# A change to a kernel

A Trainium2 kernel in raw Bass. Each change is traced through the code before it is run; then its result is given, and at the end why.

## The inputs

The reference program's inputs, by name, type and shape:

~~~text
x: float32 [128, 64, 128]
adj: float32 [64, 64]
L0_gnn_w1_loop: float32 [128, 128]
L0_gnn_w1_neigh: float32 [128, 128]
L0_gnn_b1: float32 [128]
L0_gnn_w2_loop: float32 [128, 128]
L0_gnn_w2_neigh: float32 [128, 128]
L0_gnn_b2: float32 [128]
L0_ffn_gate_w: float32 [128, 8]
L0_ffn_gate_b: float32 [8]
L0_ffn_W1: float32 [8, 128, 256]
L0_ffn_b1: float32 [8, 256]
L0_ffn_W2: float32 [8, 256, 128]
L0_ffn_b2: float32 [8, 128]
L1_gnn_W1: float32 [128, 128]
L1_gnn_b1: float32 [128]
L1_gnn_W2: float32 [128, 128]
L1_gnn_b2: float32 [128]
L1_ffn_Wr: float32 [128, 8]
L1_ffn_br: float32 [8]
L1_ffn_W1: float32 [8, 128, 256]
L1_ffn_b1: float32 [8, 256]
L1_ffn_W2: float32 [8, 256, 128]
L1_ffn_b2: float32 [8, 128]
L1_ffn_gamma: float32 [128]
L1_ffn_beta: float32 [128]
~~~

## The kernel

This version passes the check below. Parts that the changes do not touch are left out, as marked.

~~~python
from contextlib import ExitStack
import numpy as np
import concourse.bass as bass
from concourse import mybir
F32 = mybir.dt.float32
BF16 = mybir.dt.bfloat16
ALU = mybir.AluOpType
ACT = mybir.ActivationFunctionType
ET = mybir.EngineType
AX_X = mybir.AxisListType.X
P = 128
GRAPHS, NODES, D = 128, 64, 128
TOKENS = GRAPHS * NODES
BLOCKS = 4
TILE = BLOCKS * P
TILES = TOKENS // TILE
PAIRS = TILES // 2
EXPERTS, HIDDEN = 8, 256
CHUNKS = HIDDEN // P
LN_EPS = 1e-5
CAPACITY = float(-(-TOKENS * 5 // 4 // EXPERTS))
GRAPHS_PER_TILE = TILE // NODES
STEPS = NODES
STEPS_PER_PAIR = STEPS // PAIRS
SECTIONS = 16
ROUNDS = 6
SPAN_LO, SPAN = -0.01, 2.04
TINY_B2 = 1e-36
BIG = 1e18
DEFLATION = 8 * 2.0 ** -24
GROUP = 4
GROUPS = 2 * GRAPHS // GROUP + EXPERTS
RING = 4
AHEAD = 2
SLOTS = GROUPS * GROUP
GCOLS = GROUP * NODES
assert GROUPS % RING == 0 and GRAPHS // GROUP <= GROUPS
CONSTS = {}
# ... lines 39 to 44 left out
    CONSTS[_name] = (_at, _at + _n)
    _at += _n
KEPT = CONSTS["spread"][0]
N_CONSTS = _at
# ... lines 49 to 51 left out
    def put(name, value):
        a, b = CONSTS[name]
        t[:, a:b] = np.asarray(value, np.float32).reshape(P, b - a)
# ... lines 55 to 74 left out
    put("number", p)
    put("starts", np.broadcast_to(GROUP * np.arange(GROUPS + AHEAD), (P, GROUPS + AHEAD)))
    put("spread", np.broadcast_to(((p[:, None] % 32 == e[None, :]) & (p[:, None] < 96))[:, :, None],
                                  (P, EXPERTS, P)))
    return t
ORDER_A = [(n, int(i)) for n, i in (item.split(":") for item in """
row:0 T1:0 h1:0 T1:1 cT1:0 G1:0 sq:0 cT1:1 h2:0 G1:1 cG1:0 rA:0 fold:0 fcopy:0 x1a:0 cG1:1 turn:0
M1:0 exp:0 tcopy:0 x1a:1 stat1:0 row:1 relu1:0 M1:1 h1:1 rB:0 sq:1 h2:1 B1:0 relu1:1 rB:1 fold:1
fcopy:1 ctok:0 turn:1 B1:1 G2:0 ctok:1 tcopy:1 rB:2 row:2 cG2:0 G2:1 h1:2 M2:0 cG2:1 stat1:1 sq:2
h2:2 M2:1 relu2:0 rB:3 aggr1:0 fold:2 fcopy:2 aggr1:1 relu2:1 turn:2 B2:0 tcopy:2 std1:0 x1b:0 row:3
std1:1 B2:1 h1:3 x1b:1 sq:3 h2:3 stat2:0 fold:3 fcopy:3 turn:3 tcopy:3 stat2:1 row:4 h1:4 aggr2:0
sq:4 h2:4 std2:0 aggr2:1 fold:4 fcopy:4 inv2:0 turn:4 std2:1 tcopy:4 apply2:0 inv2:1 row:5 h1:5 T2:0
sq:5 apply2:1 h2:5 rB:4 fold:5 fcopy:5 cT2:0 turn:5 tcopy:5 row:6 gT:0 h1:6 T2:1 cg:0 logit:0 inv1:0
inv1:1 sq:6 apply1:0 h2:6 fold:6 fcopy:6 apply1:1 turn:6 tcopy:6 row:7 h1:7 cT2:1 logit:1 sq:7 h2:7
fold:7 fcopy:7 turn:7 tcopy:7""".split())]
FRONT = ("stat1", "aggr1", "std1", "inv1", "apply1")
ROUTE = ("rA", "exp", "rB", "gT", "cg")
def walk_a(engine, item, begin=lambda where, it: None):
    def body(it, front, route, first):
        for name, i in ORDER_A:
            if name in FRONT:
                if front:
                    item(name, i, it + 1, False)
            elif name in ROUTE:
                if route:
                    item(name, i, it - 1, False)
            else:
                item(name, i, it, first)
    begin("before", 0)
    for name, i in ORDER_A:
        if name in FRONT:
            item(name, i, 0, True)
    begin("first", 0)
    body(0, True, False, True)
    with engine.Fori(1, PAIRS - 1) as it:
        begin("loop", it)
        body(it, True, True, False)
    begin("last", 0)
    body(PAIRS - 1, False, True, False)
    begin("after", 0)
    for name, i in ORDER_A:
        if name in ROUTE:
            item(name, i, PAIRS - 1, False)
UNITS = [(u, e) for u in (0, 1) for e in range(EXPERTS)]
ROWS_PER_UNIT = NODES // len(UNITS)
def build(nc, x, adj, a0, b0, a1, b1, consts, out):
    ctx = ExitStack()
    with ctx:
        def sb(name, shape, dt=F32):
            return ctx.enter_context(nc.sbuf_tensor(name, shape, dt))
        def sem(name):
            return ctx.enter_context(nc.semaphore(name))
        X = sb("X", [P, TOKENS // P, D])
        XT = sb("XT", [P, TOKENS + GCOLS])
# ... lines 129 to 144 left out
        C = sb("C", [P, KEPT])
# ... lines 146 to 150 left out
        lapl = sb("lapl", [P, P])
        red = sb("red", [P, 3, NODES])
        A, AH_Q = red[:, 0, :], red[:, 1:3, :]
        H = sb("H", [P, P])
        vrow = sb("vrow", [P, NODES + 1])
        hs_ = sb("hs_", [P, 24])
        diag = sb("diag", [P, NODES])
        offd = sb("offd", [P, NODES])
# ... lines 159 to 177 left out
        split = sb("split", [P, 2 * BLOCKS, 96], BF16)
        V = sb("V", [P, 14, NODES])
# ... lines 180 to 192 left out
        bank = [ctx.enter_context(nc.psum_tensor(f"bank{i}", [P, TILE], F32)) for i in range(8)]
        def const(name):
            a, b = CONSTS[name]
            return C[:, a:b]
        ident = const("ident")
        ones = const("ones")
        xd = x.rearrange("(k g) n d -> (g n) k d", g=P // NODES)
        od = out.rearrange("(k g) n d -> (g n) k d", g=P // NODES)
        s = {n: sem(n) for n in (
            "loaded", "x_in", "cleared", "adj_in", "spread_in",
            "prep_pe", "prep_act", "prep_dve", "dve0", "dve1", "dve2", "dve3", "dveA_before", "dveA_first", "dveA_loop", "dveA_last", "dveA_after", "dveB", "dveC", "dveE_first", "dveE_loop", "dveE_last", "phase", "var", "r_exp", "x3",
            "stat1", "aggr1", "std1", "inv1", "apply1", "T1", "G1", "cT1", "cG1", "M1", "relu1", "B1",
            "ctok", "G2", "cG2", "M2", "relu2", "B2", "x1a", "x1b", "stat2", "aggr2", "std2", "inv2",
            "apply2", "T2", "cT2", "logit", "rA", "exp", "rB", "gT", "cg", "row", "h1", "sq", "h2", "fold",
            "fcopy", "turn", "tcopy", "kept_T", "weights", "lo_in", "lo_set",
            "up", "wide_ps", "act", "scaled", "down", "y_sb", "y_ps", "x2", "lo_ps",
            "bias", "started", "x_group", "w_group", "up1", "act1", "scaled1", "down1", "added", "beta1",
            "e_in", "e_T", "e_stat", "e_std", "e_inv", "e_norm", "e_done", "stored0", "stored1",
            "v_pe", "v_dve", "v_act",
            "c_norm", "c_std", "c_stat", "c_agg", "c_aggsb", "c_h", "c_hT", "c_o", "c_osb", "c_y", "c_x3",
            "c_xT", "c_xTsb", "c_sum",
            "r_pe", "r_act", "r_dve")}
        block = ctx.enter_context(nc.Block())
        def numbers(engine, table, at, count, largest):
            return nc.values_load_multi_w_load_instructions(
                table[0:1, bass.ds(at, count)], engines=(engine,), min_val=0, max_val=largest,
                skip_runtime_bounds_check_because="the table is clamped to this range")[1]
        def group_x(i):
            return work[8 + i // 2][:, (i % 2) * GCOLS:(i % 2 + 1) * GCOLS]
        def halves(tile):
            return tile[:, 0:GCOLS], tile[:, GCOLS:2 * GCOLS]
        def tile3(ap):
            return ap.rearrange("p (k d) -> p k d", d=D)
        LOADS = 21
        @block.sync
        def _(sp):
            L = s["loaded"]
            sp.dma_start(C[:], consts[:, 0:KEPT]).then_inc(L, 16)
            sp.wait_ge(s["cleared"], 1)
            sp.dma_start(adjB[0:NODES, 0:NODES], adj).then_inc(s["adj_in"], 16)
            sp.dma_start(adjB[NODES:P, NODES:P], adj).then_inc(s["adj_in"], 16)
            for i, w in enumerate(a0[k] for k in ("w1_loop", "w1_neigh", "w2_loop", "w2_neigh")):
                sp.dma_start(gw[:, i, :], w).then_inc(L, 16)
            for i in range(2):
                sp.dma_start(gw[:, 4 + i, :], a1[("W1", "W2")[i]]).then_inc(L, 16)
            for i, b in enumerate((a0["b1"], a0["b2"], a1["b1"])):
                sp.dma_start(gb[:, i:i + 1], b.rearrange("(p a) -> p a", a=1)).then_inc(L, 16)
            sp.dma_start(X[:, 0:BLOCKS, :], xd[:, 0:BLOCKS, :]).then_inc(s["x_in"], 16)
            sp.dma_start(gate_w[:, 0, :], b0["gate_w"]).then_inc(L, 16)
            sp.dma_start(gate_w[:, 1, :], b1["Wr"]).then_inc(L, 16)
            at = 0
            for v in (a1["b2"], b1["gamma"], b1["beta"], b0["gate_b"], b1["br"]):
                n = v.shape[0]
                sp.dma_start(wide[:, at:at + n],
                             v.rearrange("(a n) -> a n", a=1).broadcast_to([P, n])).then_inc(L, 16)
                at += n
            for t in range(1, TILES):
                sp.dma_start(X[:, t * BLOCKS:(t + 1) * BLOCKS, :],
                             xd[:, t * BLOCKS:(t + 1) * BLOCKS, :]).then_inc(s["x_in"], 16)
            for g in range(3):
                sp.dma_start(b0raw[32 * g:32 * g + EXPERTS, 0, :], b0["b2"]).then_inc(L, 16)
            sp.dma_start(b1b[:], b1["b2"]).then_inc(L, 16)
            sp.dma_start(flag[:].rearrange("p k i -> p (k i)"),
                         consts[:, KEPT:N_CONSTS]).then_inc(s["spread_in"], 16)
            with sp.Fori(0, PAIRS // 2) as it:
                for half in (0, 1):
                    for u in (0, 1):
                        t = 4 * it + 2 * half + u
                        sp.wait_ge(s["e_done"], t + 1)
                        sp.dma_start(od[:, bass.ds(t * BLOCKS, BLOCKS), :],
                                     tile3(work[2 * half + u][:])).then_inc(s[f"stored{half}"], 16)
            for half in (0, 1):
                sp.wait_ge(s[f"stored{half}"], 16 * TILES // 2)
        @block.gpsimd
        def _(pool):
            nc.gpsimd.memset(adjB[:], 0.0)
            nc.gpsimd.memset(red[:], 0.0)
            nc.gpsimd.memset(H[:], 0.0)
            nc.gpsimd.memset(vrow[:], 0.0)
            nc.gpsimd.memset(V[:], 0.0)
            nc.gpsimd.memset(XT[:, TOKENS:TOKENS + GCOLS], 0.0)
            nc.gpsimd.memset(total_T[:, TOKENS:TOKENS + GCOLS], 0.0)
            nc.gpsimd.memset(b0raw[:], 0.0)
            nc.gpsimd.memset(split[:], 0.0).then_inc(s["cleared"], 1)
            for wa, wb, ba, src in ((W0a, W0b, b0a, b0),
                                    (W1[:, :, 0:HIDDEN], W1[:, :, HIDDEN:2 * HIDDEN]
                                     .rearrange("p e (c d) -> p c e d", d=D), b1a, b1)):
                pool.dma_start(wa, src["W1"].rearrange("e d f -> d e f")).then_inc(s["weights"], 16)
                for c in range(CHUNKS):
                    pool.dma_start(wb[:, c], src["W2"][:, c * P:(c + 1) * P, :].rearrange("e p d -> p e d")) \
                        .then_inc(s["weights"], 16)
                    with nc.allow_non_contiguous_dma("a bias by hidden feature"):
                        pool.dma_start(ba[:, c], src["b1"][:, c * P:(c + 1) * P].rearrange("e p -> p e")) \
                            .then_inc(s["weights"], 16)
            with pool.Fori(0, PAIRS) as it:
                for u in (0, 1):
                    pool.wait_ge(s["cT2"], 2 * it + u + 1)
                    nc.gpsimd.tensor_copy(XT[:, bass.ds((2 * it + u) * TILE, TILE)], work[2 + u][:]) \
                        .then_inc(s["kept_T"], 1)
            pool.wait_ge(s["phase"], 3 * 5)
            beta = wide[:, 2 * D:3 * D]
            with pool.Fori(0, TILES) as t:
                for k in range(BLOCKS):
                    last = nc.gpsimd.tensor_tensor(X[:, bass.ds(t * BLOCKS + k, 1), :],
                                                   X[:, bass.ds(t * BLOCKS + k, 1), :],
                                                   beta.rearrange("p (a d) -> p a d", a=1), ALU.add)
                last.then_inc(s["beta1"], 1)
            pool.wait_ge(s["phase"], 3 * 6)
            def gather(it):
                for i in range(RING):
                    n = it * RING + i
                    graphs = numbers(ET.Pool, slot_graph, n * GROUP, GROUP, GRAPHS + GROUP - 1)
                    if type(n) is not int:
                        pool.wait_ge(s["up1"], n - RING + 1)
                    for g, graph in enumerate(graphs):
                        last = nc.gpsimd.tensor_copy(group_x(i)[:, g * NODES:(g + 1) * NODES],
                                                     XT[:, bass.ds(graph * NODES, NODES)])
                    last.then_inc(s["x_group"], 1)
            gather(0)
            with pool.Fori(1, GROUPS // RING) as it:
                gather(it)
        T, G, HB = bank[0:2], bank[2:4], bank[4:6]
        M, E = bank[6], bank[7]
        def end_phase(eng, n):
            eng.drain().then_inc(s["phase"], 1)
            eng.wait_ge(s["phase"], 3 * n)
        @block.tensor
        def _(pe):
            def mm(o, l, r, start=True, stop=True):
                return nc.tensor.matmul(o, l, r, start=start, stop=stop)
            def transposes(dst, src):
                for k in range(BLOCKS):
                    last = nc.tensor.transpose(dst[:, k * P:(k + 1) * P], src[:, k * P:(k + 1) * P], ident)
                return last
            pe.wait_ge(s["loaded"], 16 * LOADS)
            pe.wait_ge(s["adj_in"], 32)
            nc.tensor.transpose(T[0][:, 0:P], adjB[:], ident).then_inc(s["prep_pe"], 1)
            pe.wait_ge(s["prep_dve"], 2)
            mm(T[1][:, 0:P], ones, work[0][:, 0:P]).then_inc(s["prep_pe"], 1)
            pe.wait_ge(s["prep_dve"], 3)
            end_phase(pe, 1)
            def item(name, i, p, first):
                n = 2 * p + i + 1
                step = p * STEPS_PER_PAIR + i
                if name == "T1":
                    pe.wait_ge(s["apply1"], n)
                    transposes(T[i], work[i]).then_inc(s["T1"], 1)
                elif name == "G1":
                    for k in range(BLOCKS):
                        last = mm(G[i][:, k * P:(k + 1) * P], work[i][:, k * P:(k + 1) * P], adjT[:])
                    last.then_inc(s["G1"], 1)
                elif name == "M1":
                    pe.wait_ge(s["cT1"], n)
                    pe.wait_ge(s["cG1"], n)
                    if not first:
                        pe.wait_ge(s["cg"], p)
                    mm(HB[i][:], gw[:, 0, :], work[2 + i][:], stop=False)
                    mm(HB[i][:], gw[:, 1, :], work[4 + i][:], start=False).then_inc(s["M1"], 1)
                elif name == "B1":
                    pe.wait_ge(s["relu1"], n)
                    transposes(T[i], work[6 + i]).then_inc(s["B1"], 1)
                elif name == "G2":
                    pe.wait_ge(s["ctok"], n)
                    for k in range(BLOCKS):
                        last = mm(G[i][:, k * P:(k + 1) * P], work[8 + i][:, k * P:(k + 1) * P], adjT[:])
                    last.then_inc(s["G2"], 1)
                elif name == "M2":
                    pe.wait_ge(s["cG2"], n)
                    mm(HB[i][:], gw[:, 2, :], work[6 + i][:], stop=False)
                    mm(HB[i][:], gw[:, 3, :], work[4 + i][:], start=False).then_inc(s["M2"], 1)
                elif name == "B2":
                    pe.wait_ge(s["relu2"], n)
                    transposes(T[i], work[8 + i]).then_inc(s["B2"], 1)
                elif name == "T2":
                    pe.wait_ge(s["apply2"], n)
                    transposes(T[i], work[10 + i]).then_inc(s["T2"], 1)
                elif name == "logit":
                    pe.wait_ge(s["cT2"], n)
                    if not first:
                        pe.wait_ge(s["rA"], p)
                    for k in range(BLOCKS):
                        c = (i * BLOCKS + k) * EXPERTS
                        last = mm(M[:, c:c + EXPERTS], work[2 + i][:, k * P:(k + 1) * P], gate_w[:, 0, :])
                    last.then_inc(s["logit"], 1)
                elif name == "gT":
                    pe.wait_ge(s["rB"], p + 1)
                    if type(p) is int:
                        pe.wait_ge(s["relu2"], 2 * PAIRS)
                    else:
                        pe.wait_ge(s["relu2"], 2 * p + 4)
                    for v in (0, 1):
                        for k in range(BLOCKS):
                            last = nc.tensor.transpose(HB[v][:].bitcast(BF16)[0:96, k * P:(k + 1) * P],
                                                       split[:, v * BLOCKS + k, :], identb[:])
                    last.then_inc(s["gT"], 1)
                elif name == "row":
                    pe.wait_ge(s["tcopy"], step + 1)
                    mm(E[:, 0:NODES], const("first_row"), A).then_inc(s["row"], 1)
                elif name == "fold":
                    pe.wait_ge(s["h2"], step + 1)
                    mm(E[:, NODES:2 * NODES], red[:, 0:2, :], H[:, 0:NODES]).then_inc(s["fold"], 1)
                elif name == "turn":
                    pe.wait_ge(s["fcopy"], step + 1)
                    mm(E[:, 2 * NODES:4 * NODES], H[:], AH_Q).then_inc(s["turn"], 1)
            walk_a(pe, item)
            end_phase(pe, 2)
            def experts(it, Wa, Wb, bias, q, multisect):
                n0 = it * len(UNITS)
                if multisect:
                    pe.wait_ge(s["lo_set"], it + 1)
                    pe.wait_ge(s[q["x2"]], 2 * it + 1)
                    mm(bank[5][:, 0:1], const("twice"), lo[:, 0:1]).then_inc(s["lo_ps"], 1)
                def down(k):
                    u, e = UNITS[k]
                    pe.wait_ge(s[q["scaled"]], n0 + k + 1)
                    for c in range(CHUNKS):
                        last = mm(bank[6 + u][:], Wb[:, c, e, :], work[4 + 2 * (k % 2) + c][:],
                                  start=False, stop=(e == EXPERTS - 1 and c == CHUNKS - 1))
                    if e == EXPERTS - 1:
                        last.then_inc(s[q["down"]], 1)
                def turn(u):
                    pe.wait_ge(s[q["y_sb"]], 2 * it + u + 1)
                    if multisect:
                        pe.wait_ge(s["lo_in"], it + 1)
                    pe.wait_ge(s[q["x2"]], 2 * it + u + 1)
                    transposes(bank[5], work[8 + u]).then_inc(s[q["y_ps"]], 1)
# ... lines 419 to 435 left out
            QB = dict(up="up", act="act", scaled="scaled", down="down", y_sb="y_sb", y_ps="y_ps", x2="x2",
                      wide=True)
            QD = dict(up="up1", act="act1", scaled="scaled1", down="down1", y_sb="y_sb1", y_ps="y_ps1",
                      x2="x3", wide=False)
            def token_bias(it, u):
                for i in range(3):
                    mm(bank[6 + u][:], b0b[:, i, :], gates3[:, bass.ds((2 * it + u) * TILE, TILE)],
                       start=(i == 0), stop=False)
            pe.wait_ge(s["kept_T"], TILES)
            pe.wait_ge(s["weights"], 16 * 2 * (1 + 2 * CHUNKS))
            with pe.Fori(0, ROUNDS + 1) as it:
                experts(it, W0a, W0b, token_bias, QB, True)
            experts(ROUNDS + 1, W0a, W0b, token_bias, QB, False)
            end_phase(pe, 3)
            N = NODES
            q = s["v_pe"]
            def after(n):
                pe.wait_ge(s["v_dve"], n)
            after(1)
            mm(bank[0][:, 0:2 * N], const("upper_half"), V[:, 0:2, :]).then_inc(q, 1)
            mm(bank[1][:, 0:1], ident[:, N - 1:N].broadcast_to([P, P]), probe[:, SECTIONS // 2:SECTIONS // 2 + 1]) \
                .then_inc(q, 1)
            after(3)
            mm(bank[2][0:N, 0:N], V[0:N, 2, :], ident[0:N, 0:N]).then_inc(q, 1)
            after(4)
            mm(bank[3][0:N, 0:N], red[0:N, 2, :], V[0:N, 3, :]).then_inc(q, 1)
            after(5)
            mm(bank[0][0:N, 0:N], lapl[0:N, 0:N], V[0:N, 4, :]).then_inc(q, 1)
            mm(bank[1][0:N, 0:N], V[0:N, 4, :], V[0:N, 4, :]).then_inc(q, 1)
            mm(bank[4][0:N, 0:N], V[0:N, 4, :], ident[0:N, 0:N]).then_inc(q, 1)
            after(6)
            mm(bank[2][0:N, 0:N], V[0:N, 4, :], V[0:N, 5, :]).then_inc(q, 1)
# ... lines 468 to 471 left out
            after(9)
            mm(bank[1][:, 0:P], const("twice")[0:N, :], V[0:N, 9:11, :]).then_inc(q, 1)
            after(10)
            nc.tensor.transpose(bank[2][:, 0:P], adjB[:], ident).then_inc(q, 1)
            end_phase(pe, 4)
            with pe.Fori(0, PAIRS) as it:
# ... lines 478 to 525 left out
            def up(n, i):
                pe.wait_ge(s["x_group"], n + 1)
                pe.wait_ge(s["w_group"], n + 1)
                if type(n) is not int or n >= 2:
                    pe.wait_ge(s["act1"], n - 1)
                for c in range(CHUNKS):
                    last = mm(halves(bank[i % 2])[c], ring[:, i, c * P:(c + 1) * P], group_x(i))
                last.then_inc(s["up1"], 1)
            def down(n, i):
                pe.wait_ge(s["scaled1"], n + 1)
                if type(n) is not int or n >= 2:
                    pe.wait_ge(s["added"], n - 1)
                for c in range(CHUNKS):
                    last = mm(bank[2 + i % 2][:, 0:GCOLS], ring[:, i, HIDDEN + c * P:HIDDEN + (c + 1) * P],
                              halves(work[2 + i % 2])[c], start=(c == 0), stop=(c == CHUNKS - 1))
                last.then_inc(s["down1"], 1)
            def groups(it, first):
                for i in range(RING):
                    n = it * RING + i
                    up(n, i)
                    if i or not first:
                        down(n - 1, (i - 1) % RING)
# ... lines 548 to 552 left out
            def rows(it, first):
                for half in (0, 1):
                    for u in (0, 1):
                        t = 4 * it + 2 * half + u
                        if not first:
                            pe.wait_ge(s["e_norm"], 2 * it + half - 1)
                        pe.wait_ge(s["e_in"], t + 1)
                        transposes(bank[4 + 2 * half + u], work[8 + 2 * half + u]).then_inc(s["e_T"], 1)
# ... lines 561 to 564 left out
        def _(act):
            def copy(o, i):
                return nc.scalar.activation(o, i, ACT.Copy)
# ... lines 568 to 573 left out
            def item(name, i, p, first):
                n = 2 * p + i + 1
                step = p * STEPS_PER_PAIR + i
                if name in ("std1", "std2"):
                    k = int(name[-1]) - 1
                    act.wait_ge(s["aggr" + name[-1]], n)
                    nc.scalar.activation(sdA[:, k, i, :], mvA[:, k, i, :, 1], ACT.Sqrt, bias=eps) \
                        .then_inc(s[name], 1)
                elif name in ("apply1", "apply2"):
                    k = int(name[-1]) - 1
                    act.wait_ge(s["inv" + name[-1]], n)
                    if k == 0 and not first:
                        act.wait_ge(s["x1a"], n - 2)
                        act.wait_ge(s["G1"], n - 2)
                    for b in range(BLOCKS):
                        last = nc.scalar.activation(work[10 * k + i][:, b * P:(b + 1) * P],
                                                    X[:, bass.ds((2 * p + i) * BLOCKS + b, 1), :],
                                                    ACT.Identity, scale=invA[:, k, i, 0, b:b + 1],
                                                    bias=invA[:, k, i, 1, b:b + 1])
                    last.then_inc(s[name], 1)
                elif name == "cT1":
                    act.wait_ge(s["T1"], n)
                    if not first:
                        act.wait_ge(s["kept_T"], n - 2)
                    copy(work[2 + i][:], T[i][:]).then_inc(s["cT1"], 1)
                elif name in ("cG1", "cG2"):
                    act.wait_ge(s[name[1:]], n)
                    copy(work[4 + i][:], G[i][:]).then_inc(s[name], 1)
                elif name == "relu1":
                    act.wait_ge(s["M1"], n)
                    nc.scalar.activation(work[6 + i][:], HB[i][:], ACT.Relu, bias=gb[:, 0:1]) \
                        .then_inc(s["relu1"], 1)
                elif name == "ctok":
                    act.wait_ge(s["B1"], n)
                    copy(work[8 + i][:], T[i][:]).then_inc(s["ctok"], 1)
                elif name == "relu2":
                    act.wait_ge(s["M2"], n)
                    nc.scalar.activation(work[8 + i][:], HB[i][:], ACT.Relu, bias=gb[:, 1:2]) \
                        .then_inc(s["relu2"], 1)
                elif name == "cT2":
                    act.wait_ge(s["T2"], n)
                    copy(work[2 + i][:], T[i][:]).then_inc(s["cT2"], 1)
                elif name == "exp":
                    act.wait_ge(s["rA"], p + 1)
                    nc.scalar.activation(rt[:, 1, :], rt[:, 0, :], ACT.Exp).then_inc(s["exp"], 1)
                elif name == "cg":
                    act.wait_ge(s["gT"], p + 1)
                    for v in (0, 1):
                        last = copy(gates3[:, bass.ds((2 * p + v) * TILE, TILE)],
                                    HB[v][:].bitcast(BF16)[0:96, 0:TILE])
                    last.then_inc(s["cg"], 1)
                elif name == "sq":
                    act.wait_ge(s["h1"], step + 1)
                    nc.scalar.activation(hs_[:, 7:8], hs_[:, 2:3], ACT.Sqrt).then_inc(s["sq"], 1)
                elif name == "fcopy":
                    act.wait_ge(s["fold"], step + 1)
                    copy(red[:, 1, :], E[:, NODES:2 * NODES]).then_inc(s["fcopy"], 1)
            walk_a(act, item)
            end_phase(act, 2)
# ... lines 633 to 646 left out
            def leave(it, u, q):
                act.wait_ge(s[q["down"]], 2 * it + u + 1)
                copy(work[8 + u][:], bank[6 + u][:]).then_inc(s[q["y_sb"]], 1)
            QB = dict(up="up", act="act", scaled="scaled", down="down", y_sb="y_sb", wide=True)
            QD = dict(up="up1", act="act1", scaled="scaled1", down="down1", y_sb="y_sb1", wide=False)
# ... lines 652 to 657 left out
            with act.Fori(0, PAIRS) as it:
                for what in ("agg", "hid", "xT"):
                    for u in (0, 1):
# ... lines 661 to 671 left out
                        else:
# ... lines 673 to 675 left out
                            act.wait_ge(s["c_xT"], n)
                            copy(XT[:, bass.ds((2 * it + u) * TILE, TILE)], HB[u][:]).then_inc(s["c_xTsb"], 1)
            end_phase(act, 5)
            for k, (o, i) in enumerate(((2, 1), (6, 5), (11, 10))):
                act.wait_ge(s["r_exp"], k + 1)
                nc.scalar.activation(rd[:, o, :], rd[:, i, :], ACT.Exp).then_inc(s["r_act"], 1)
            end_phase(act, 6)
            def weights(expert, i):
                copy(ring[:, i, :].unsqueeze(1), W1[:, bass.ds(expert, 1), :]).then_inc(s["w_group"], 1)
            def groups(it, first):
                for i in range(RING):
# ... lines 687 to 704 left out
            def fixed_place(h, half):
                for u in (0, 1):
                    copy(work[8 + 2 * half + u][:], total_T[:, bass.ds((2 * h + u) * TILE, TILE)]) \
                        .then_inc(s["e_in"], 1)
# ... lines 709 to 728 left out
            with act.Fori(1, PAIRS // 2 - 1) as it:
                norms(it, False, False)
            norms(PAIRS // 2 - 1, False, True)
        @block.vector
        def _(dve):
            V_ = nc.vector
            class Link:
                def __init__(self, name, it=0, per=0):
                    self.sem, self.base, self.per, self.n = s[name], it * per, per, 0
                def __call__(self, ins):
                    self.n += 1
                    ins.then_inc(self.sem, 1)
                    dve.wait_ge(self.sem, self.base + self.n)
                def done(self):
                    assert not self.per or self.n == self.per, self.n
            def part(link, at=15):
                V_.tensor_copy(hold[:, at:at + 1], const("eps"))
            def norm_stats(link, src, ready, n):
                part(link)
                for k in range(BLOCKS):
                    last = V_.bn_stats(st[:, k, :], src[:, k, :])
                link(last)
                part(link)
                for k in range(BLOCKS):
                    last = V_.bn_aggr(mv[:, k, :], st[:, k, :])
                link(last)
                V_.tensor_copy(r1[:, 2, 0:1], mv[:, 0, 0:1]).then_inc(s[ready], 1)
            def norm_apply(link, dst, src, std, n):
                dve.wait_ge(s[std], n)
                link(V_.reciprocal(sd[:, 1, :], sd[:, 0, :]))
                for k in range(BLOCKS):
                    last = V_.tensor_scalar(dst[:, k, :], src[:, k, :], mv[:, k, 0:1], sd[:, 1, k:k + 1],
                                            ALU.subtract, ALU.mult)
                return last
# ... lines 763 to 787 left out
            link(V_.tensor_scalar(vs[:, 5:6], vs[:, 5:6], vs[:, 6:7], vs[:, 4:5], ALU.mult, ALU.mult))
            V_.tensor_scalar(work[0][:, 0:P], ident, vs[:, 5:6], None, ALU.mult).then_inc(s["prep_dve"], 1)
            link(V_.tensor_scalar(work[1][:, 0:P], ident, vs[:, 3:4], None, ALU.mult))
            link(V_.tensor_tensor(work[1][:, P:2 * P], adjB[:], adjT[:], ALU.add))
            link(V_.scalar_tensor_tensor(work[1][:, 0:P], work[1][:, P:2 * P], -0.5, work[1][:, 0:P],
                                         ALU.mult, ALU.add))
            dve.wait_ge(s["prep_pe"], 2)
            link(V_.scalar_tensor_tensor(lapl[:], work[1][:, 0:P], vs[:, 5:6], T[1][:, 0:P],
                                         ALU.mult, ALU.mult))
            V_.tensor_copy(A, lapl[:, 0:NODES]).then_inc(s["tcopy"], 1)
            V_.tensor_copy(red[:, 2, :], ident[:, 0:NODES]).then_inc(s["prep_dve"], 1)
            end_phase(dve, 1)
            gate_b = wide[:, 3 * D:3 * D + EXPERTS]
            PB = 2 * BLOCKS
            def by_block(ap):
                return ap.rearrange("p (k e) -> p k e", e=EXPERTS)
            def over_experts(ap):
                return ap.unsqueeze(2).broadcast_to([P, PB, EXPERTS])
            h = [hs_[:, i:i + 1] for i in range(24)]
            alpha, sigma, total, sign, nz, snz, nrm = h[0], h[1], h[2], h[3], h[5], h[6], h[7]
            vv, inv, vcol0, vcol, vsc, nz2 = h[9], h[10], h[11], h[12], h[13], h[15]
            g4 = pairs3[:, 0, :].rearrange("p (k e f) -> p k e f", e=EXPERTS, f=EXPERTS)
            q4 = pairs3[:, 1, :].rearrange("p (k e f) -> p k e f", e=EXPERTS, f=EXPERTS)
            k3 = pairs3[:, 1, :].rearrange("p (k g) -> p k g", g=EXPERTS * EXPERTS)
            scrap = rec[:].rearrange("p i k -> p (i k)")
            assert ORDER_A.index(("h1", 0)) < ORDER_A.index(("rB", 4))
            def item(name, i, p, first, link):
                n = 2 * p + i + 1
                step = p * STEPS_PER_PAIR + i
                if name in ("stat1", "x1a", "x1b", "stat2"):
                    xs = X[:, bass.ds((2 * p + i) * BLOCKS, BLOCKS), :]
                k = 0 if name[-1] == "1" else 1
# ... lines 820 to 837 left out
                elif name == "x1a":
                    dve.wait_ge(s["T1"], n)
                    dve.wait_ge(s["G1"], n)
                    V_.scalar_tensor_tensor(xs, tile3(work[i][:]), 0.5, xs, ALU.mult, ALU.add) \
                        .then_inc(s["x1a"], 1)
                elif name == "x1b":
                    dve.wait_ge(s["B2"], n)
                    dve.wait_ge(s["x1a"], n)
                    V_.scalar_tensor_tensor(xs, tile3(T[i][:]), 0.5, xs, ALU.mult, ALU.add) \
                        .then_inc(s["x1b"], 1)
                    dve.wait_ge(s["x1b"], n)
                elif name == "rA":
                    dve.wait_ge(s["logit"], 2 * p + 2)
                    L = rt[:, 0, :]
                    link(V_.tensor_tensor(by_block(L), by_block(M[:, 0:PB * EXPERTS]),
                                          gate_b.unsqueeze(1).broadcast_to([P, PB, EXPERTS]), ALU.add))
                    link(V_.reduce_max(r1[:, 0, :], by_block(L), AX_X))
                    V_.tensor_tensor(by_block(L), by_block(L), over_experts(r1[:, 0, :]), ALU.subtract) \
                        .then_inc(s["rA"], 1)
                elif name == "rB":
                    p_, rank, cw, rest = (rt[:, j, :] for j in (2, 3, 4, 5))
# ... lines 859 to 861 left out
                    if i == 0:
                        dve.wait_ge(s["exp"], p + 1)
                        link(V_.reduce_sum(r1[:, 1, :], by_block(rt[:, 1, :]), AX_X))
                        link(V_.reciprocal(r1[:, 0, :], r1[:, 1, :]))
# ... lines 866 to 878 left out
                    else:
                        link(V_.tensor_copy(split[:, :, 0:8], by_block(cw)))
                        link(V_.tensor_tensor(by_block(rest), by_block(cw), split[:, :, 0:8], ALU.subtract))
                        link(V_.tensor_copy(split[:, :, 32:40], by_block(rest)))
                        link(V_.tensor_tensor(by_block(rest), by_block(rest), split[:, :, 32:40],
                                              ALU.subtract))
                        V_.tensor_copy(split[:, :, 64:72], by_block(rest)).then_inc(s["rB"], 1)
                elif name == "h1":
                    dve.wait_ge(s["row"], step + 1)
                    link(V_.tensor_tensor(vrow[:, 1:NODES], E[:, 1:NODES],
                                          C[:, bass.ds(CONSTS["strip"][0] + step + 1, NODES - 1)], ALU.mult))
                    V_.tensor_tensor_reduce(out=scrap[:, 0:NODES - 1], in0=vrow[:, 1:NODES],
                                            in1=vrow[:, 1:NODES], scale=1.0, scalar=0.0, op0=ALU.mult,
                                            op1=ALU.add, accum_out=total).then_inc(s["h1"], 1)
                    link(V_.tensor_tensor_reduce(out=scrap[:, NODES:2 * NODES - 2], in0=vrow[:, 2:NODES],
                                                 in1=vrow[:, 2:NODES], scale=1.0, scalar=1e-30,
                                                 op0=ALU.mult, op1=ALU.add, accum_out=sigma))
                    V_.tensor_copy(diag[:, bass.ds(step, 1)], E[:, 0:1])
                    V_.tensor_tensor(vcol0, A[:, 0:1], C[:, bass.ds(CONSTS["below"][0] + step, 1)], ALU.mult)
                    V_.tensor_copy(alpha, vrow[:, 1:2])
                    V_.tensor_scalar(sign, vrow[:, 1:2], 0.0, 2.0, ALU.is_ge, ALU.mult)
                    V_.tensor_scalar(nz2, sigma, 2e-30, -2.0, ALU.is_gt, ALU.mult)
                    link(V_.tensor_scalar(nz, sigma, 2e-30, None, ALU.is_gt))
                    link(V_.scalar_tensor_tensor(snz, sign, -1.0, nz, ALU.add, ALU.mult))
                elif name == "h2":
                    dve.wait_ge(s["sq"], step + 1)
                    link(V_.scalar_tensor_tensor(vrow[:, 1:2], nrm, snz, alpha, ALU.mult, ALU.add))
                    link(V_.scalar_tensor_tensor(vv, vrow[:, 1:2], vrow[:, 1:2], sigma, ALU.mult, ALU.add))
                    V_.reciprocal(inv, vv)
                    link(V_.scalar_tensor_tensor(vcol, const("second"), vrow[:, 1:2], vcol0,
                                                 ALU.mult, ALU.add))
                    link(V_.tensor_scalar(vsc, vcol, inv, nz2, ALU.mult, ALU.mult))
                    V_.scalar_tensor_tensor(H[:, 0:NODES], vrow[:, 1:NODES + 1], vsc, const("turned"),
                                            ALU.mult, ALU.add).then_inc(s["h2"], 1)
                    V_.scalar_tensor_tensor(offd[:, bass.ds(step, 1)], vrow[:, 1:2], nz, alpha,
                                            ALU.mult, ALU.subtract)
                elif name == "tcopy":
                    dve.wait_ge(s["turn"], step + 1)
                    V_.tensor_copy(red[:, 0:3:2, :], E[:, 2 * NODES:4 * NODES]
                                   .rearrange("p (a n) -> p a n", n=NODES)).then_inc(s["tcopy"], 1)
            links_a = {}
            def begin(where, it):
                if where == "loop":
                    links_a["now"] = Link("dveA_loop", it - 1, LINKS_A)
                else:
                    links_a["now"] = Link("dveA_" + where)
            walk_a(dve, lambda name, i, p, first: item(name, i, p, first, links_a["now"]), begin)
            N = NODES
            link = Link("dve1")
            link(V_.tensor_scalar(offd[:], offd[:], -1.0, None, ALU.mult))
            link(V_.tensor_tensor(rec[:, 0:4, :].rearrange("p a b -> p (a b)"), offd[:], offd[:], ALU.mult))
            sq = rec[:, 0:4, :].rearrange("p a b -> p (a b)")
            link(V_.tensor_scalar(sq, sq, TINY_B2, -1.0, ALU.max, ALU.mult))
            V_.tensor_copy(b2n[0:N, 0:N - 1], sq[0:N, 0:N - 1])
            V_.tensor_copy(dcat[0:N, :], diag[0:N, :])
            V_.tensor_copy(b2n[N:P, 0:N - 1], sq[N:P, N - 2::-1])
            V_.memset(lo[:], SPAN_LO).then_inc(s["lo_set"], 1)
            V_.tensor_copy(dcat[N:P, :], diag[N:P, N - 1::-1]).then_inc(s["x2"], 1)
            end_phase(dve, 2)
            def round_begin(link, it):
                dve.wait_ge(s["lo_ps"], it + 1)
                V_.tensor_copy(lo[:, 0:1], bank[5][:, 0:1]).then_inc(s["lo_in"], 1)
                dve.wait_ge(s["lo_in"], it + 1)
                link(V_.tensor_scalar(probe[:], const("iota"), C[:, bass.ds(CONSTS["widths"][0] + it, 1)],
                                      lo[:, 0:1], ALU.mult, ALU.add))
                link(V_.tensor_tensor(piv[:], probe[:].unsqueeze(1).broadcast_to([P, N, SECTIONS]),
                                      dcat[:].unsqueeze(2).broadcast_to([P, N, SECTIONS]), ALU.subtract))
            def sturm_rows(link, k):
                for i in range(k * ROWS_PER_UNIT, (k + 1) * ROWS_PER_UNIT):
                    if i:
                        link(V_.scalar_tensor_tensor(piv[:, i, :], rec[:, i - 1, :], b2n[:, i - 1:i],
                                                     piv[:, i, :], ALU.mult, ALU.add))
                    link(V_.reciprocal(rec[:, i, :], piv[:, i, :]))
            def round_end(link, it):
                link(V_.tensor_scalar(flag[:], piv[:].rearrange("p i k -> p k i"), 0.0, None, ALU.is_gt))
                link(V_.reduce_sum(cnt[:, 0, :], flag[:], AX_X))
                link(V_.tensor_scalar(cnt[:, 1, :], cnt[:, 0, :], const("which"), 0.0, ALU.is_le, ALU.add,
                                      accum_out=lo[:, 1:2]))
                link(V_.tensor_scalar(lo[:, 2:3], lo[:, 1:2], -1.0, None, ALU.add))
                V_.scalar_tensor_tensor(lo[:, 0:1], lo[:, 2:3], C[:, bass.ds(CONSTS["widths"][0] + it, 1)],
                                        lo[:, 0:1], ALU.mult, ALU.add).then_inc(s["lo_set"], 1)
            def add_tile(it, u):
                xs = X[:, bass.ds((2 * it + u) * BLOCKS, BLOCKS), :]
                dve.wait_ge(s["y_ps"], 2 * it + u + 1)
                V_.tensor_tensor(xs, tile3(bank[5][:]), xs, ALU.add).then_inc(s["x2"], 1)
# ... lines 964 to 989 left out
            def give(ins):
                ins.then_inc(s["v_dve"], 1)
# ... lines 992 to 994 left out
            F = [flag[0:N, i, :] for i in range(SECTIONS)]
# ... lines 996 to 1050 left out
            I = ident[0:N, 0:N]
# ... lines 1052 to 1114 left out
            def softmax(src, shifted, exped, dst, k, count=EXPERTS):
                link(V_.reduce_max(one[0], src, AX_X))
                V_.tensor_scalar(shifted, src, one[0], None, ALU.subtract).then_inc(s["r_exp"], 1)
                dve.wait_ge(s["r_act"], k)
# ... lines 1119 to 1205 left out
            def scale(n, i):
                gate = slot_gate[:, bass.ds(n * GROUP, GROUP)].unsqueeze(1).unsqueeze(3) \
                    .broadcast_to([P, CHUNKS, GROUP, NODES])
                dve.wait_ge(s["act1"], n + 1)
                V_.tensor_tensor(*(w[:].rearrange("p (c g n) -> p c g n", c=CHUNKS, n=NODES)
                                   for w in (work[2 + i % 2], work[i % 2])), gate, ALU.mult) \
                    .then_inc(s["scaled1"], 1)
            def add(n, i, graphs):
                dve.wait_ge(s["down1"], n + 1)
                if type(n) is not int or n:
                    dve.wait_ge(s["added"], n)
                for g, graph in enumerate(graphs):
                    cols = bass.ds(graph * NODES, NODES)
                    last = V_.tensor_tensor(total_T[:, cols], bank[2 + i % 2][:, g * NODES:(g + 1) * NODES],
                                            total_T[:, cols], ALU.add)
                last.then_inc(s["added"], 1)
            def groups(it, first):
                for i in range(RING):
                    n = it * RING + i
                    if i or not first:
                        graphs = numbers(ET.DVE, slot_graph, (n - 1) * GROUP, GROUP, GRAPHS + GROUP - 1)
                    scale(n, i)
                    if i or not first:
                        add(n - 1, (i - 1) % RING, graphs)
# ... lines 1230 to 1247 left out
            def inverses(h, half, link):
                dve.wait_ge(s["e_std"], h + 1)
                link(V_.reciprocal(invE[:, half, 0], sdE[:, half]))
                V_.scalar_tensor_tensor(invE[:, half, 1], mvE[:, half, :, :, 0], -1.0, invE[:, half, 0],
                                        ALU.mult, ALU.mult).then_inc(s["e_inv"], 1)
            def results(h, half, link):
                dve.wait_ge(s["e_norm"], h + 1)
                res = [tile3(work[2 * half + u][:]) for u in (0, 1)]
                V_.tensor_tensor(res[0], res[0], gamma, ALU.mult)
                link(V_.tensor_tensor(res[1], res[1], gamma, ALU.mult))
                for u in (0, 1):
                    V_.tensor_tensor(res[u], res[u], X[:, bass.ds((2 * h + u) * BLOCKS, BLOCKS), :], ALU.add) \
                        .then_inc(s["e_done"], 1)
            def norms(it, first, link):
                for half in (0, 1):
                    h = 2 * it + half
                    stats(h, half, link)
                    if half or not first:
                        results(h - 1, 1 - half, link)
                    inverses(h, half, link)
# ... lines 1268 to 1274 left out
LINKS_A, LINKS_B, LINKS_C, LINKS_E = 82, 133, 14, 8
SQRT_AT = 2
LAYERS = (
# ... lines 1278 to 1282 left out
def kernel(**inputs):
# ... lines 1284 to 1287 left out
    def given(name, array):
        arrays[name] = np.ascontiguousarray(array)
        return nc.dram_tensor(name, arrays[name].shape, F32, kind="ExternalInput").ap()
# ... lines 1291 to 1294 left out
    out = nc.dram_tensor("out", (GRAPHS, NODES, D), F32, kind="ExternalOutput").ap()
# ... lines 1296 to 1298 left out
~~~

## The check

Each version is built for the chip and then run in the instruction-level simulator with its race detector on. The run must end, and the outputs must be finite and agree with the reference within bounds. A version can fail by a data race, a semaphore race, a deadlock, NaN or inf, wrong values, a read of memory that it has not written, or a refusal by the build. The simulator fills memory that was never written with NaN and refuses most reads of bytes that still belong to an earlier tile. The race detector takes semaphore waits and drains, with what follows from them, as order. Queue order serves between TensorE's matmuls and transposes, except in the row-tile case below; on another engine it does not order a compute instruction's write after an earlier compute instruction's read, whatever the distance. It also counts as data races, when nothing orders them, two engines on one PSUM bank and 32-partition quadrant, reads included; two matmuls from different row tiles of one tiling mode into one bank and quadrant; and two Pool instructions in which different Q7 cores both read or both write the same 16 partitions, the cores being counted from each operand's start partition. A wait on an engine's compute instruction covers its earlier compute instructions. Most reads of SBUF or PSUM bytes last written under another tensor's name are refused, padding included.

## Change 1, to the kernel above

~~~diff
--- before.py
+++ after.py
@@ -78,15 +78,14 @@
                                   (P, EXPERTS, P)))
     return t
 ORDER_A = [(n, int(i)) for n, i in (item.split(":") for item in """
-row:0 T1:0 h1:0 T1:1 cT1:0 G1:0 sq:0 cT1:1 h2:0 G1:1 cG1:0 rA:0 fold:0 fcopy:0 x1a:0 cG1:1 turn:0
-M1:0 exp:0 tcopy:0 x1a:1 stat1:0 row:1 relu1:0 M1:1 h1:1 rB:0 sq:1 h2:1 B1:0 relu1:1 rB:1 fold:1
-fcopy:1 ctok:0 turn:1 B1:1 G2:0 ctok:1 tcopy:1 rB:2 row:2 cG2:0 G2:1 h1:2 M2:0 cG2:1 stat1:1 sq:2
-h2:2 M2:1 relu2:0 rB:3 aggr1:0 fold:2 fcopy:2 aggr1:1 relu2:1 turn:2 B2:0 tcopy:2 std1:0 x1b:0 row:3
-std1:1 B2:1 h1:3 x1b:1 sq:3 h2:3 stat2:0 fold:3 fcopy:3 turn:3 tcopy:3 stat2:1 row:4 h1:4 aggr2:0
-sq:4 h2:4 std2:0 aggr2:1 fold:4 fcopy:4 inv2:0 turn:4 std2:1 tcopy:4 apply2:0 inv2:1 row:5 h1:5 T2:0
-sq:5 apply2:1 h2:5 rB:4 fold:5 fcopy:5 cT2:0 turn:5 tcopy:5 row:6 gT:0 h1:6 T2:1 cg:0 logit:0 inv1:0
-inv1:1 sq:6 apply1:0 h2:6 fold:6 fcopy:6 apply1:1 turn:6 tcopy:6 row:7 h1:7 cT2:1 logit:1 sq:7 h2:7
-fold:7 fcopy:7 turn:7 tcopy:7""".split())]
+h1:0 T1:0 T1:1 cT1:0 G1:0 rA:0 sq:0 G1:1 cT1:1 h2:0 cG1:0 cG1:1 x1a:0 fold:0 M1:0 fcopy:0 x1a:1
+exp:0 stat1:0 turn:0 relu1:0 M1:1 h1:1 rB:0 sq:1 h2:1 B1:0 relu1:1 ctok:0 rB:1 fold:1 B1:1 fcopy:1
+ctok:1 turn:1 G2:0 h1:2 G2:1 cG2:0 rB:2 sq:2 M2:0 cG2:1 h2:2 stat1:1 fold:2 M2:1 fcopy:2 relu2:0
+rB:3 aggr1:0 turn:2 relu2:1 B2:0 h1:3 std1:0 B2:1 x1b:0 sq:3 h2:3 x1b:1 fold:3 fcopy:3 stat2:0
+turn:3 h1:4 stat2:1 sq:4 h2:4 aggr2:0 fold:4 fcopy:4 aggr2:1 std2:0 turn:4 std2:1 h1:5 inv2:0 sq:5
+h2:5 apply2:0 inv2:1 fold:5 aggr1:1 fcopy:5 apply2:1 turn:5 rB:4 T2:0 h1:6 gT:0 std1:1 T2:1 cT2:0
+inv1:0 sq:6 logit:0 cT2:1 h2:6 apply1:0 logit:1 inv1:1 fold:6 fcopy:6 apply1:1 turn:6 h1:7 cg:0 sq:7
+h2:7 fold:7 fcopy:7 turn:7""".split())]
 FRONT = ("stat1", "aggr1", "std1", "inv1", "apply1")
 ROUTE = ("rA", "exp", "rB", "gT", "cg")
 def walk_a(engine, item, begin=lambda where, it: None):
@@ -203,8 +202,8 @@
             "prep_pe", "prep_act", "prep_dve", "dve0", "dve1", "dve2", "dve3", "dveA_before", "dveA_first", "dveA_loop", "dveA_last", "dveA_after", "dveB", "dveC", "dveE_first", "dveE_loop", "dveE_last", "phase", "var", "r_exp", "x3",
             "stat1", "aggr1", "std1", "inv1", "apply1", "T1", "G1", "cT1", "cG1", "M1", "relu1", "B1",
             "ctok", "G2", "cG2", "M2", "relu2", "B2", "x1a", "x1b", "stat2", "aggr2", "std2", "inv2",
-            "apply2", "T2", "cT2", "logit", "rA", "exp", "rB", "gT", "cg", "row", "h1", "sq", "h2", "fold",
-            "fcopy", "turn", "tcopy", "kept_T", "weights", "lo_in", "lo_set",
+            "apply2", "T2", "cT2", "logit", "rA", "exp", "rB", "gT", "cg", "h1", "sq", "h2", "fold",
+            "fcopy", "turn", "kept_T", "weights", "lo_in", "lo_set",
             "up", "wide_ps", "act", "scaled", "down", "y_sb", "y_ps", "x2", "lo_ps",
             "bias", "started", "x_group", "w_group", "up1", "act1", "scaled1", "down1", "added", "beta1",
             "e_in", "e_T", "e_stat", "e_std", "e_inv", "e_norm", "e_done", "stored0", "stored1",
@@ -330,6 +329,8 @@
             pe.wait_ge(s["prep_dve"], 2)
             mm(T[1][:, 0:P], ones, work[0][:, 0:P]).then_inc(s["prep_pe"], 1)
             pe.wait_ge(s["prep_dve"], 3)
+            mm(E[:, 0:NODES], const("first_row"), A)
+            mm(E[:, 2 * NODES:4 * NODES], ident, red[:, 0:3:2, :]).then_inc(s["turn"], 1)
             end_phase(pe, 1)
             def item(name, i, p, first):
                 n = 2 * p + i + 1
@@ -385,14 +386,12 @@
                             last = nc.tensor.transpose(HB[v][:].bitcast(BF16)[0:96, k * P:(k + 1) * P],
                                                        split[:, v * BLOCKS + k, :], identb[:])
                     last.then_inc(s["gT"], 1)
-                elif name == "row":
-                    pe.wait_ge(s["tcopy"], step + 1)
-                    mm(E[:, 0:NODES], const("first_row"), A).then_inc(s["row"], 1)
                 elif name == "fold":
                     pe.wait_ge(s["h2"], step + 1)
                     mm(E[:, NODES:2 * NODES], red[:, 0:2, :], H[:, 0:NODES]).then_inc(s["fold"], 1)
                 elif name == "turn":
                     pe.wait_ge(s["fcopy"], step + 1)
+                    mm(E[:, 0:NODES], H[:, 0:1].broadcast_to([P, P]), red[:, 1, :])
                     mm(E[:, 2 * NODES:4 * NODES], H[:], AH_Q).then_inc(s["turn"], 1)
             walk_a(pe, item)
             end_phase(pe, 2)
@@ -794,7 +793,7 @@
             dve.wait_ge(s["prep_pe"], 2)
             link(V_.scalar_tensor_tensor(lapl[:], work[1][:, 0:P], vs[:, 5:6], T[1][:, 0:P],
                                          ALU.mult, ALU.mult))
-            V_.tensor_copy(A, lapl[:, 0:NODES]).then_inc(s["tcopy"], 1)
+            V_.tensor_copy(A, lapl[:, 0:NODES])
             V_.tensor_copy(red[:, 2, :], ident[:, 0:NODES]).then_inc(s["prep_dve"], 1)
             end_phase(dve, 1)
             gate_b = wide[:, 3 * D:3 * D + EXPERTS]
@@ -810,7 +809,10 @@
             q4 = pairs3[:, 1, :].rearrange("p (k e f) -> p k e f", e=EXPERTS, f=EXPERTS)
             k3 = pairs3[:, 1, :].rearrange("p (k g) -> p k g", g=EXPERTS * EXPERTS)
             scrap = rec[:].rearrange("p i k -> p (i k)")
-            assert ORDER_A.index(("h1", 0)) < ORDER_A.index(("rB", 4))
+            assert ORDER_A.index(("turn", 0)) < ORDER_A.index(("rB", 4))
+            def take_turned():
+                return V_.tensor_copy(red[:, 0:3:2, :], E[:, 2 * NODES:4 * NODES]
+                                      .rearrange("p (a n) -> p a n", n=NODES))
             def item(name, i, p, first, link):
                 n = 2 * p + i + 1
                 step = p * STEPS_PER_PAIR + i
@@ -884,7 +886,7 @@
                                               ALU.subtract))
                         V_.tensor_copy(split[:, :, 64:72], by_block(rest)).then_inc(s["rB"], 1)
                 elif name == "h1":
-                    dve.wait_ge(s["row"], step + 1)
+                    dve.wait_ge(s["turn"], step + 1)
                     link(V_.tensor_tensor(vrow[:, 1:NODES], E[:, 1:NODES],
                                           C[:, bass.ds(CONSTS["strip"][0] + step + 1, NODES - 1)], ALU.mult))
                     V_.tensor_tensor_reduce(out=scrap[:, 0:NODES - 1], in0=vrow[:, 1:NODES],
@@ -894,7 +896,8 @@
                                                  in1=vrow[:, 2:NODES], scale=1.0, scalar=1e-30,
                                                  op0=ALU.mult, op1=ALU.add, accum_out=sigma))
                     V_.tensor_copy(diag[:, bass.ds(step, 1)], E[:, 0:1])
-                    V_.tensor_tensor(vcol0, A[:, 0:1], C[:, bass.ds(CONSTS["below"][0] + step, 1)], ALU.mult)
+                    take_turned()
+                    V_.tensor_tensor(vcol0, E[:, 2 * NODES:2 * NODES + 1], C[:, bass.ds(CONSTS["below"][0] + step, 1)], ALU.mult)
                     V_.tensor_copy(alpha, vrow[:, 1:2])
                     V_.tensor_scalar(sign, vrow[:, 1:2], 0.0, 2.0, ALU.is_ge, ALU.mult)
                     V_.tensor_scalar(nz2, sigma, 2e-30, -2.0, ALU.is_gt, ALU.mult)
@@ -905,17 +908,13 @@
                     link(V_.scalar_tensor_tensor(vrow[:, 1:2], nrm, snz, alpha, ALU.mult, ALU.add))
                     link(V_.scalar_tensor_tensor(vv, vrow[:, 1:2], vrow[:, 1:2], sigma, ALU.mult, ALU.add))
                     V_.reciprocal(inv, vv)
+                    V_.scalar_tensor_tensor(offd[:, bass.ds(step, 1)], vrow[:, 1:2], nz, alpha,
+                                            ALU.mult, ALU.subtract)
                     link(V_.scalar_tensor_tensor(vcol, const("second"), vrow[:, 1:2], vcol0,
                                                  ALU.mult, ALU.add))
                     link(V_.tensor_scalar(vsc, vcol, inv, nz2, ALU.mult, ALU.mult))
                     V_.scalar_tensor_tensor(H[:, 0:NODES], vrow[:, 1:NODES + 1], vsc, const("turned"),
                                             ALU.mult, ALU.add).then_inc(s["h2"], 1)
-                    V_.scalar_tensor_tensor(offd[:, bass.ds(step, 1)], vrow[:, 1:2], nz, alpha,
-                                            ALU.mult, ALU.subtract)
-                elif name == "tcopy":
-                    dve.wait_ge(s["turn"], step + 1)
-                    V_.tensor_copy(red[:, 0:3:2, :], E[:, 2 * NODES:4 * NODES]
-                                   .rearrange("p (a n) -> p a n", n=NODES)).then_inc(s["tcopy"], 1)
             links_a = {}
             def begin(where, it):
                 if where == "loop":
@@ -925,6 +924,8 @@
             walk_a(dve, lambda name, i, p, first: item(name, i, p, first, links_a["now"]), begin)
             N = NODES
             link = Link("dve1")
+            dve.wait_ge(s["turn"], STEPS + 1)
+            link(take_turned())
             link(V_.tensor_scalar(offd[:], offd[:], -1.0, None, ALU.mult))
             link(V_.tensor_tensor(rec[:, 0:4, :].rearrange("p a b -> p (a b)"), offd[:], offd[:], ALU.mult))
             sq = rec[:, 0:4, :].rearrange("p a b -> p (a b)")
~~~

### Trace

1. The hunks in order.
- `ORDER_A`: `row` and `tcopy` items go and the other items are reordered.
- Semaphores `row` and `tcopy` are removed.
- PE prologue: two matmuls into E (bank 7), columns 0:64 and 128:256, with one `turn` increment.
- PE items: `row` goes; `turn` gains a matmul into E[:, 0:64] from `H[:, 0:1]` and `red[:, 1, :]`.
- DVE prologue: the copy to `A` loses its increment.
- The assert names `turn:0`, and `take_turned` is defined.
- `h1` waits on `turn`, calls `take_turned()`, and `vcol0` reads E[:, 128:129].
- `h2`: the `offd` write moves up; `tcopy` goes.
- DVE tail: a wait for `turn` 65 and a linked `take_turned`.

2. Turn counts. The prologue adds 1 and the 64 steps add 64. `h1` waits `step + 1`: 1 at step 0 (the prologue), 33 at step 32 (turn of step 31), 64 at step 63 (turn of step 62). The tail waits `STEPS + 1` = 65, the last turn. The counts match.

3. Prologue operands. `pe.wait_ge(s["prep_dve"], 3)` precedes the new matmuls. The third increment sits on the copy into `red[:, 2, :]`, which follows the copy into `A`, so both are covered. `red[:, 0:3:2, :]` gives 2 x 64 = 128 columns, which fits E[:, 128:256] inside the bank. Both matmuls start a group. The Trainium skill's PSUM page says a starting matmul clears bits and not data, so the second leaves columns 0:64 intact, and neither accumulates later. DVE reads E only after `end_phase(dve, 1)`.

4. Is the new first row the same value? The removed `row` broadcast row 0 of the new A. The turned A is `H.T @ (A H)`, with A H in `red[:, 1, :]` after `fcopy`. Its row 0 is `H[:, 0].T @ red[:, 1, :]`. With `H[:, 0:1].broadcast_to([P, P])` as stationary operand, every output partition gets this sum over the same 128 contraction rows that the turn matmul uses. The value is the same. The printed `ident[:, N - 1:N].broadcast_to([P, P])` has the same operand form. At step 0 `first_row` still supplies the row, and `ident` passes A and Q through unchanged.

5. Can `take_turned` overwrite `red` too early? It writes slots 0 and 2. Their readers are fold and turn of the previous step. `dve.wait_ge(s["turn"], step + 1)` covers that turn and the fold and row matmul before it on PE. At step 0 it covers the prologue matmuls. The next fold waits `h2` at `step + 1`, which follows `take_turned` on DVE, so fresh A and Q are visible.

6. E bank conflicts. In `h1` DVE reads columns 0:64, 128:256 and 128:129. PE next writes E in fold, behind `h2`. ACT reads E in `fcopy` after fold. PE writes again in turn, behind `fcopy`. No two engines hold bank 7 together. `vcol0` takes one PSUM input and one SBUF input, which is legal on VectorE.

7. Write after read on `H`, `vrow`, `alpha` and `nz`. With `tcopy` gone, what orders the next `vrow` write after the `H` instruction's read? The chain is `h2` to fold to `fcopy` to turn, which the next `h1` awaits. `offd` used to follow the `h2` increment and would fall outside this chain. It now precedes `link(... vcol ...)`, so it is covered. It reads `vrow[:, 1:2]` after the linked write. The `vrow`, `alpha` and `nz` writes of the next step are therefore ordered. The `vcol0` write is covered by the later linked `nz`. `H` is rewritten only after `h1` saw the turn and row matmuls finish.

8. `red[:, 1, :]` is rewritten by ACT after `fold`, which PE issues after the previous row and turn. PE completes matmuls in program order, as the Trainium skill's TensorE page states. This closes.

9. Recurrence in the new order: h1:0, sq:0, h2:0, fold:0, fcopy:0, turn:0, h1:1 stand in that order. The middle trip turn:3, h1:4, sq:4, h2:4, fold:4 does too, and so does the end: turn:6, h1:7, sq:7, h2:7, fold:7, fcopy:7, turn:7. All 8 steps are present. No cycle appears here.

10. Graph layers. Both M1 items follow their cT1 and cG1. B1 follows relu1, G2 follows ctok, M2 follows cG2, B2 follows relu2, and T2 follows apply2. Logit follows cT2. HB is safe because B1:i, waiting `relu1`, stands before M2:i. T is safe: B1 follows M1's `cT1` wait, B2 follows G2's `ctok` wait, and T2 follows apply2, which follows inv2 and so x1b. Both logits wait `cT2` before the next T1. G is safe by M1's `cG1` wait and M2's `cG2` wait.

11. Routing. rA:0, exp:0, rB:0, rB:4, gT:0, cg:0 are in order, and relu2:1 precedes gT:0. `M1` waits `cg >= p`; printed cg increments before trip p number p - 1, with gT later on PE. One initial increment must therefore sit in left-out lines, since the earlier version ended; this change does not edit it. The late cg:0 still stands before the next trip's M1 on every engine.

12. Does `split` still have its guard? rB:4 overwrites what the previous trip's gT read. gT:0 stands before turn:6, and h1:7 awaits turn:6. For the last rB:4 in "after", h1:7 of "last" already covers gT. This closes, and the new assert holds, as turn:0 precedes rB:4.

13. Link counts. `h1` keeps 4 links and `h2` keeps 4. `tcopy` had none. `LINKS_A` = 82 still fits. The tail adds one link to an object with `per` 0, whose count grows by itself.

14. Norms. aggr1:1 now comes after stat2 and aggr2, where it used to come before stat2:0. Could stat2:1 overwrite the statistics it needs? `mvA`, `sdA` and `invA` are indexed by `k` and `i`. The raw statistics buffer is in left-out lines of `item`, so it cannot be settled; `k` is set just before them for both layers. std1:1 follows aggr1:1, inv1:1 follows std1:1, and apply1:1 follows that. The order is complete.

15. The tail's `take_turned` waits for the last turn and is linked before later use of `red[:, 2, :]`. Phase 4 gets final Q. `diag` and `offd` are written in every step before the tail.

16. Weighing. No printed line fails. The riskiest new access is the write of `red` slots 0 and 2 inside `h1`, closed by `dve.wait_ge(s["turn"], step + 1)` and PE order. The remaining doubt is the unseen statistics buffer behind the late aggr1:1, which could give wrong values. The forecast is a pass.

Verdict before the run: it passes the check (chance of passing: 81 in 100).

### Result

The version passed the check.

## Why change 1 passed

A near version failed with a data race:

~~~text
RaceCondition: Single-core race (core 0)
WRITE(vrow) without proper synchronization with prior op READ(vrow) which is DVE instruction #71, but this WRITE is only synchronized with DVE instructions through #70.
Prior Instruction I-2865 : DVE TensorScalarPtr out=[dt.float32@offd_set:[[64, 128], [1, 1]]] in=[dt.float32@vrow_set+1:[[65, 128], [1, 1]], dt.float32@hs__set+5:[[24, 128], [1, 1]], dt.float32@hs__set:[[24, 128], [1, 1]]] op0=AluOpType.mult reverse0=False op1=AluOpType.subtract reverse1=False apply_transpose=False is_tensor_scalar_addr=False is_scalar_tensor_tensor=True is_tensor_tensor_scan=False negate_second_output=False 
[cut]
~~~

From that version to this one:

~~~diff
--- before.py
+++ after.py
@@ -732,6 +732,4 @@
         def _(dve):
             V_ = nc.vector
-            CNT = {}
-            import atexit; atexit.register(lambda: print("LINKS",CNT))
             class Link:
                 def __init__(self, name, it=0, per=0):
@@ -739,9 +737,8 @@
                 def __call__(self, ins):
                     self.n += 1
-                    CNT[self.sem.name if hasattr(self.sem,"name") else str(self.sem)]=self.n
                     ins.then_inc(self.sem, 1)
                     dve.wait_ge(self.sem, self.base + self.n)
                 def done(self):
-                    pass
+                    assert not self.per or self.n == self.per, self.n
             def part(link, at=15):
                 V_.tensor_copy(hold[:, at:at + 1], const("eps"))
@@ -912,4 +909,6 @@
                     link(V_.scalar_tensor_tensor(vv, vrow[:, 1:2], vrow[:, 1:2], sigma, ALU.mult, ALU.add))
                     V_.reciprocal(inv, vv)
+                    V_.scalar_tensor_tensor(offd[:, bass.ds(step, 1)], vrow[:, 1:2], nz, alpha,
+                                            ALU.mult, ALU.subtract)
                     link(V_.scalar_tensor_tensor(vcol, const("second"), vrow[:, 1:2], vcol0,
                                                  ALU.mult, ALU.add))
@@ -917,6 +916,4 @@
                     V_.scalar_tensor_tensor(H[:, 0:NODES], vrow[:, 1:NODES + 1], vsc, const("turned"),
                                             ALU.mult, ALU.add).then_inc(s["h2"], 1)
-                    V_.scalar_tensor_tensor(offd[:, bass.ds(step, 1)], vrow[:, 1:2], nz, alpha,
-                                            ALU.mult, ALU.subtract)
             links_a = {}
             def begin(where, it):
~~~

The easiest place to break was `offd` in `h2`. It reads `vrow[:, 1:2]`, `nz` and `alpha`, all rewritten by the next `h1`.

In the earlier kernel it stood after the `h2` increment, yet was safe. The later DVE `tcopy` increment covered it, PE's `row` waited on that, and `h1` waited on `row`. The change removes this chain. Now `dve.wait_ge(s["turn"], step + 1)` reaches back through `fcopy` and `fold` only to the `h2` increment.

The near version left `offd` behind that increment. Its message names exactly this read: out `offd`, in `vrow_set+1`, `hs__set+5`, `hs__set`, DVE instruction #71, with the write ordered only through #70. #70 is likely the `H` instruction that carries the increment.

This version puts `offd` before `link(V_.scalar_tensor_tensor(vcol, ...))`, so both that link and the `h2` increment cover the read. The deciding rule is the check's: a wait covers an instruction's earlier ones, and DVE queue order does not order a write after an earlier read.

The moved `take_turned()` holds too: the same `turn` wait follows all PE reads of `red` slots 0 and 2.

On a chip. No chip run of this version is shown, and a pass in the simulator leaves that open.

The trace in hindsight. The forecast was right. Step 7 decided it: it asks what orders the next `vrow` write once `tcopy` is gone, says `offd` after the increment "would fall outside this chain", and closes it by the new place before `link`. The near run confirms that.

Recounted: `turn` reaches 1 + 64 = 65; `h1` and `h2` keep 4 links each. Step 11 inferred an initial `cg` increment from left-out lines: trip p's `M1` waits for p while p - 1 printed ones precede it. Step 14 left the raw statistics buffer open. The pass settles both for the checker, without showing the lines.

To carry over. When a handshake is removed from a VectorE loop, list the reads issued after the last increment that remains, and check that each stands before an increment or link that the next trip's overwriting instruction has awaited.
